# Gated long-convolution mixing with a context, then a top-2 expert layer

A Trainium2 kernel in raw Bass, and a series of changes to it. Each change is traced through the code, then its result is given.

The kernel handles sixteen batches in four groups of four. Each engine runs its own list of slots, and `due` and `unit_at` say which step of which group falls into a slot. Per head, the gpsimd engine multiplies normalised x by the context into `kv`, the tensor engine convolves the product with a Toeplitz block into one of three `Y` banks, and the vector engine weighs it; `halve` and `reduce` then sum over the rows of the head. The two `T` banks serve all `pe.transpose` calls and the skip sums in the order of `TURNS`, the experts run as high and low parts in `M`, and routing, the turned gates and the expert bias use `R`. Counting semaphores order everything across engines.

## The reference

~~~python
import numpy as np
import jax
import jax.numpy as jnp
def _softmax(x, axis=-1):
    return jax.nn.softmax(x, axis=axis)
def _gelu(x):
    return jax.nn.gelu(x, approximate=True)
def _silu(x):
    return jax.nn.silu(x)
def _sigmoid(x):
    return jax.nn.sigmoid(x)
def _layernorm(x, axis=-1, eps=1e-05):
    m = jnp.mean(x, axis=axis, keepdims=True)
    v = jnp.var(x, axis=axis, keepdims=True)
    return (x - m) / jnp.sqrt(v + eps)
def _scatter_add(tgt, idx, src, axis=0):
    return tgt.at[idx].add(src)
def _segment_sum(src, seg, n):
    return jax.ops.segment_sum(src, seg, n)
kernel_name = 'mk_flamingo_gated_d1_seqx_r8_472787'
def setup_inputs(seed: int=0):
    np.random.seed(seed)
    _w = jnp.asarray
    def _rec_inputs():
        import jax
        import jax.numpy as jnp
        _rk = jax.random.key(seed)
        x = -0.0002928 + 1 * jax.random.normal(jax.random.fold_in(_rk, 1), (16, 128, 256), jnp.float32)
        _lenS = 128 - jax.random.randint(jax.random.fold_in(_rk, 7), (16,), 0, max(1, 128 // 4) + 1, jnp.int32)
        _lenS2 = 128 - jax.random.randint(jax.random.fold_in(_rk, 8), (16,), 0, max(1, 128 // 4) + 1, jnp.int32)
        fside_S2_0 = -0.00337071 + 1.01897 * jax.random.normal(jax.random.fold_in(_rk, 11), (128,), jnp.float32)
        _ctx_2048P = jax.random.normal(jax.random.fold_in(_rk, 12), (16, 16, 256), jnp.float32)
        _ctx_2048c = jax.random.dirichlet(jax.random.fold_in(_rk, 512), 0.3 * jnp.ones((16,), jnp.float32), (16, 128))
        _ctx_2048t = jnp.einsum('bsk,bkd->bsd', _ctx_2048c, _ctx_2048P)
        _ctx_2048t = _ctx_2048t * jax.lax.rsqrt(jnp.mean(jnp.square(_ctx_2048t)) + 1e-12) * 0.953939
        ctx_2048 = 0.000675642 + 1.00031 * (_ctx_2048t + 0.3 * jax.random.normal(jax.random.fold_in(_rk, 612), (16, 128, 256), jnp.float32))
        _g = jax.random.normal(jax.random.fold_in(_rk, 9001), (2, 1), jnp.float32)
        _g = jnp.sign(_g) * jnp.maximum(jnp.abs(_g), 1.0) + (_g == 0) * 1.0
        g_xattn = _g[0]
        g_ffn = _g[1]
        return (x, fside_S2_0, ctx_2048, g_xattn, g_ffn)
    x, fside_S2_0, ctx_2048, g_xattn, g_ffn = _rec_inputs()
    def _L0_xattn_setup():
        import jax, jax.numpy as jnp
        import numpy as np
        key = jax.random.key(seed)
        ks = jax.random.split(key, 5)
        B, D, L, NH = (2, 128, 256, 8)
        H = D // NH
        return {'v': jax.random.normal(ks[0], (B, D, L), jnp.float32), 'k': jax.random.normal(ks[1], (H, L), jnp.float32) * 0.1, 'bias': jax.random.normal(ks[2], (D,), jnp.float32), 'x1': jax.random.normal(ks[3], (B, D, L), jnp.float32), 'x2': jax.random.normal(ks[4], (B, D, L), jnp.float32), 'num_heads': NH}
    _L0_xattn_all = _L0_xattn_setup()
    _L0_xattn_in = {k: v for k, v in _L0_xattn_all.items() if k in ('k',)}
    del _L0_xattn_all
    def _L0_ffn_setup():
        import jax, jax.numpy as jnp
        import numpy as np
        K_TOP = 2
        key = jax.random.key(seed)
        k0, k1, k2 = jax.random.split(key, 3)
        B, S, D, E, F = (4, 256, 256, 8, 256)
        x = jax.random.normal(k0, (B, S, D), dtype=jnp.float32)
        Wr = jax.random.normal(k1, (D, E), dtype=jnp.float32) * 0.02
        We = jax.random.normal(k2, (E, D, F), dtype=jnp.float32) * 0.02
        be = jnp.zeros((E, F), dtype=jnp.float32)
        return {'x': x, 'Wr': Wr, 'We': We, 'be': be}
    _L0_ffn_all = _L0_ffn_setup()
    _L0_ffn_in = {k: v for k, v in _L0_ffn_all.items() if k in ('Wr', 'We', 'be')}
    del _L0_ffn_all
    return {'x': x, 'fside_S2_0': fside_S2_0, 'ctx_2048': ctx_2048, 'g_xattn': g_xattn, 'g_ffn': g_ffn, 'L0_xattn_k': _L0_xattn_in['k'], 'L0_ffn_Wr': _L0_ffn_in['Wr'], 'L0_ffn_We': _L0_ffn_in['We'], 'L0_ffn_be': _L0_ffn_in['be']}
def reference(x, fside_S2_0, ctx_2048, g_xattn, g_ffn, L0_xattn_k, L0_ffn_Wr, L0_ffn_We, L0_ffn_be):
    import jax
    import jax.numpy as jnp
    def _L0_xattn_ref(v, k, bias, x1, x2, num_heads):
        import jax, jax.numpy as jnp
        import numpy as np
        B, D, L = v.shape
        H = D // num_heads
        fft_size = 2 * L
        vr = v.reshape(B, H, num_heads, L)
        x1r = x1.reshape(B, H, num_heads, L)
        x2r = x2.reshape(B, H, num_heads, L)
        kv = vr[:, :, :, None, :] * x2r[:, :, None, :, :]
        k_f = jnp.fft.rfft(k.astype(jnp.float32), n=fft_size)
        y = jnp.fft.irfft(jnp.fft.rfft(kv, n=fft_size) * k_f[None, :, None, None, :], n=fft_size)[..., :L]
        skip = bias.astype(jnp.float32).reshape(H, num_heads)[None, :, :, None, None]
        y = y + kv * skip
        out = jnp.einsum('bhijl,bhil->bhjl', y, x1r)
        return out.reshape(B, D, L)
    def _L0_ffn_ref(x, Wr, We, be):
        import jax, jax.numpy as jnp
        import numpy as np
        K_TOP = 2
        logits = jnp.einsum('bsd,de->bse', x, Wr)
        w, sel = jax.lax.top_k(logits, K_TOP)
        w = jax.nn.softmax(w, axis=-1)
        E = We.shape[0]
        gate = jnp.einsum('bsk,bske->bse', w, jax.nn.one_hot(sel, E, dtype=w.dtype))
        out = jnp.zeros(x.shape[:2] + (We.shape[2],), dtype=x.dtype)
        for e in range(E):
            out = out + gate[..., e:e + 1] * (jnp.einsum('bsd,df->bsf', x, We[e]) + be[e])
        return out
    x = x + jnp.tanh(g_xattn[0]) * _L0_xattn_ref(_layernorm(x, axis=-1), L0_xattn_k, fside_S2_0, ctx_2048, ctx_2048, 8)
    x = x + jnp.tanh(g_ffn[0]) * _L0_ffn_ref(_layernorm(x, axis=-1), L0_ffn_Wr, L0_ffn_We, L0_ffn_be)
    return x
_drawn_inputs = setup_inputs
def setup_inputs(seed=0):
    import zlib
    import numpy as np
    out = dict(_drawn_inputs(seed))
    spreads = {'L0_ffn_be': (0.0, 0.459)}
    factors = {}
    for name, (base, spread) in spreads.items():
        noise = np.random.default_rng([zlib.crc32(name.encode()), seed]).standard_normal(out[name].shape)
        drawn = base * np.exp(spread * noise) if base else spread * noise
        out[name] = jnp.asarray(drawn.astype(out[name].dtype))
    for name, factor in factors.items():
        out[name] = (out[name] * factor).astype(out[name].dtype)
    return out
~~~

## The kernel

This version passes the check below.

~~~python
import concourse.bass as bass
from concourse import mybir
from concourse.alu_op_type import AluOpType as ALU
from contextlib import ExitStack
F32 = mybir.dt.float32
F32R = mybir.dt.float32r
U32 = mybir.dt.uint32
ACT = mybir.ActivationFunctionType
P = 128
B, S, L = 16, 128, 256
H = 16
J = S // H
E, F = 8, 256
TOP = 2
EPS = 1e-5
BG = 4
G = B // BG
LB = L // P
PAIR = J * J
HALF = 2
BH = BG // HALF
QUADS = 4
QH = H // QUADS
UNITS = BG * E // 2
KPAD = P + L
LAG = 17
SLOTS = H + LAG + G * UNITS
KVS = 8
WCH = 8
WCW = LB * E * F // WCH
def due(slot, at, later=0):
    g, h = divmod(slot - later, H)
    return (g + at[1],) if h == at[0] and 0 <= g + at[1] < G else ()
def unit_at(slot):
    k = slot - H - LAG
    return (divmod(k, UNITS),) if 0 <= k < G * UNITS else ()
AT_STATS, AT_ROOT, AT_SCALES, AT_NORM = (0, 1), (4, 1), (6, 1), (6, 1)
AT_PRODUCTS, AT_V, AT_C, AT_SKIP, AT_TERM, AT_XT = (9, 1), (9, 1), (11, 1), (13, 1), (13, 1), (6, 0)
HALVE_LATER, REDUCE_LATER = 7, 6
AT_MIX, AT_RESIDUAL, AT_ROOT1, AT_NORM1 = (4, -1), (4, -1), (5, -1), (7, -1)
AT_XN, AT_ROUND, AT_REST = (9, -1), (9, -1), (9, -1)
AT_ROUTE, AT_TOP, AT_GATES = (12, -1), (12, -1), (13, -1)
AT_GATES_T, AT_BIAS0, AT_START0, AT_BIAS1, AT_START1 = (15, -1), (0, -2), (1, -2), (2, -2), (2, -2)
def due(slot, at, later=0):
    g, h = divmod(slot - later, H)
    return (g + at[1],) if h == at[0] and 0 <= g + at[1] < G else ()
def unit_at(slot):
    k = slot - H - LAG
    return (divmod(k, UNITS),) if 0 <= k < G * UNITS else ()
V, C, SKIP, MIX, XN = "v", "ctx", "skip", "mix", "xn"
TURNS = [(V, 0), (C, 0), (SKIP, 0)]
for _slot in range(SLOTS):
    for _kind, _at in ((MIX, AT_MIX), (XN, AT_XN), (V, AT_V), (C, AT_C), (SKIP, AT_SKIP)):
        TURNS += [(_kind, _g) for _g in due(_slot, _at)]
def turn_count(kind, g, c):
    return HALF * TURNS.index((kind, g)) + c + 1
def build(nc, x, bias, ctx_in, g_xattn, g_ffn, toep_in, wr, we, be, out):
    es = ExitStack()
    with es:
        def sb(name, shape, dt=F32):
            return es.enter_context(nc.sbuf_tensor(name, shape, dt))
        def sem(name):
            return es.enter_context(nc.semaphore(name))
        def bank(name, shape):
            return es.enter_context(nc.psum_tensor(name, shape, F32))
        ident = sb("ident", [P, P])
        head_ones = sb("head_ones", [P, P])
        toep = sb("toep", [P, H, L])
        we_f = sb("we_f", [P, LB, E, F])
        we_hi = sb("we_hi", [P, LB, E, F], F32R)
        we_lo = sb("we_lo", [P, LB, E, F], F32R)
        wr_f = sb("wr_f", [P, LB, E])
        wr_hi = sb("wr_hi", [P, LB, E], F32R)
        wr_lo = sb("wr_lo", [P, LB, E], F32R)
        be_sb = sb("be_sb", [E, F])
        bias_sb = sb("bias_sb", [P, 1])
        bias_g = sb("bias_g", [P, 1])
        g_raw = sb("g_raw", [P, 2])
        g_tanh = sb("g_tanh", [P, 2])
        g_half = sb("g_half", [P, 2])
        eps = sb("eps", [P, 1])
        iota_e = sb("iota_e", [P, E])
        x_sb = sb("x_sb", [P, B * L])
        stats = sb("stats", [P, B, 6])
        mv = sb("mv", [P, B, 2])
        sd = sb("sd", [P, B])
        rstd = sb("rstd", [P, B])
        shift = sb("shift", [P, B])
        ctx_sb = sb("ctx_sb", [P, BG, L])
        v_sb = sb("v_sb", [P, BG, L])
        w_sb = sb("w_sb", [P, BG, L])
        t_sb = sb("t_sb", [P, BG, L])
        xt_sb = sb("xt_sb", [P, BG, L])
        vT = sb("vT", [P, 2, LB, BG, S])
        cT = sb("cT", [P, 2, LB, BG, S])
        kv = sb("kv", [P, KVS, LB * BG, J, J])
        z_sb = sb("z_sb", [P, 2, QH, LB * BG, J, J])
        z4 = sb("z4", [P, 2, QH, LB * BG, J // 2, J])
        z2 = sb("z2", [P, QH, LB * BG, J // 4, J])
        mixT = sb("mixT", [P, LB * BG, H, J])
        x1 = sb("x1", [P, BG, L])
        stats1 = sb("stats1", [P, BG, 6])
        mv1 = sb("mv1", [P, BG, 2])
        sd1 = sb("sd1", [P, BG])
        rstd1 = sb("rstd1", [P, BG])
        xn = sb("xn", [P, BG, L])
        xnT_hi = sb("xnT_hi", [P, 2, BG, LB, S], F32R)
        xnT_lo = sb("xnT_lo", [P, 2, BG, LB, S], F32R)
        logits = sb("logits", [P, BG, E])
        top8 = sb("top8", [P, BG, 8])
        idx8 = sb("idx8", [P, BG, 8], U32)
        idxf = sb("idxf", [P, BG, TOP])
        diff = sb("diff", [P, BG])
        tdiff = sb("tdiff", [P, BG])
        wts = sb("wts", [P, BG, TOP])
        gk = sb("gk", [P, TOP, BG, E])
        gate = sb("gate", [P, 2, BG, E])
        gateT = sb("gateT", [E, BG, S])
        acc = sb("acc", [P, 2, BG, F])
        Y = [bank(f"Y{n}", [P, LB * BG, PAIR]) for n in range(3)]
        M = [bank(f"M{n}", [P, 2, F]) for n in range(2)]
        T = [bank(f"T{n}", [P, 4, P]) for n in range(2)]
        R = bank("R", [P, 512])
        x_in, ctx_s = [sem(f"x_loaded{g}") for g in range(G)], sem("ctx_loaded")
        toep_s = [sem(f"toep_loaded{q}") for q in range(QUADS)]
        we_in, small_in, g_in = sem("we_loaded"), sem("small_loaded"), sem("gains_loaded")
        ident0, ident_s = sem("ident_zeroed"), sem("ident_ready")
        ones0, ones1, ones_s = sem("ones_filled"), sem("ones_cut"), sem("head_ones_ready")
        iota_s, eps_s, tanh_s, gains_s = sem("iota_ready"), sem("eps_ready"), sem("tanh_ready"), sem("gains_ready")
        we_hi_s, we_lo_s = sem("we_hi_ready"), sem("we_lo_ready")
        wr_hi_s, wr_lo_s = sem("wr_hi_ready"), sem("wr_lo_ready")
        stats_s, mv_s, sd_s = sem("stats_ready"), sem("mean_var_ready"), sem("sd_ready")
        rstd_s, shift_s = sem("rstd_ready"), sem("shift_ready")
        v_s, w_s, t_s, xt_s = sem("v_ready"), sem("w_ready"), sem("bias_term_ready"), sem("xt_ready")
        turn_s = sem("turn_ready")
        vcT_s = sem("vT_cT_ready")
        kv_s, y_s, z_s = sem("kv_ready"), sem("y_ready"), sem("z_ready")
        z4_s, z2_s, mixT_s = sem("z4_ready"), sem("z2_ready"), sem("mixT_ready")
        x1_s, stats1_s, mv1_s = sem("x1_ready"), sem("stats1_ready"), sem("mean_var1_ready")
        sd1_s, rstd1_s, xn_s = sem("sd1_ready"), sem("rstd1_ready"), sem("xn_ready")
        xhi_s, xlo_s = sem("xnT_hi_ready"), sem("xnT_lo_ready")
        logit_s, lcopy_s, top_s, idx_s = sem("logits_ready"), sem("logits_copied"), sem("top_ready"), sem("index_ready")
        idxf_s, diff_s, tdiff_s, wts_s = sem("idxf_ready"), sem("diff_ready"), sem("tdiff_ready"), sem("weights_ready")
        gk_s, gate_s = sem("gate_parts_ready"), sem("gate_ready")
        gT_s, gTc_s, zb_s = sem("gateT_in_psum"), sem("gateT_ready"), sem("expert_bias_ready")
        start_s, acc_s, add_s = sem("acc_started"), sem("acc_half_added"), sem("unit_added")
        m_s = sem("unit_ready")
        out_s = [[sem(f"out_stored{n}_{b}") for b in range(BG)] for n in range(2)]
        def after(eng, s, n):
            if n > 0:
                eng.wait_ge(s, n)
        def half(t, c):
            return t[:, BH * c:BH * (c + 1)].rearrange("p b l -> p (b l)")
        def piece(t, n):
            return t[:].rearrange("p n e f -> p (n e f)")[:, WCW * n:WCW * (n + 1)]
        block = es.enter_context(nc.Block())
        @block.sync
        def _(sp):
            def load_x(g):
                sp.dma_start(x_sb[:, g * BG * L:(g + 1) * BG * L].rearrange("p (b l) -> p b l", l=L),
                             x[g * BG:(g + 1) * BG].rearrange("b s l -> s b l")).then_inc(x_in[g], 16)
            def load_ctx(g):
                after(sp, t_s, HALF * g)
                sp.dma_start(ctx_sb[:], ctx_in[g * BG:(g + 1) * BG].rearrange("b s l -> s b l")).then_inc(ctx_s, 16)
            def load_toep(q):
                sp.dma_start(toep[:, QH * q:QH * (q + 1), :], toep_in[:, QH * q:QH * (q + 1), :]).then_inc(toep_s[q], 16)
            load_x(0)
            load_ctx(0)
            load_toep(0)
            load_toep(1)
            load_x(1)
            load_toep(2)
            load_toep(3)
            for n in range(LB):
                sp.dma_start(we_f[:, n], we[:, P * n:P * (n + 1)].rearrange("e p f -> p e f")).then_inc(we_in, 16)
            for g in range(2, G):
                load_x(g)
            load_ctx(1)
            for slot in range(SLOTS):
                for g in due(slot, AT_TERM, 2):
                    if g + 1 < G:
                        load_ctx(g + 1)
                for g, u in unit_at(slot):
                    if u % (UNITS // BG) == UNITS // BG - 1:
                        b = u // (UNITS // BG)
                        sp.wait_ge(add_s, UNITS * g + u + 1)
                        sp.dma_start(out[g * BG + b], acc[:, g % 2, b, :]).then_inc(out_s[g % 2][b], 16)
            for g in (G - 2, G - 1):
                for b in range(BG):
                    sp.wait_ge(out_s[g % 2][b], 16 * (g // 2 + 1))
        @block.gpsimd
        def _(pool):
            pool.memset(ident[:], 0.0).then_inc(ident0, 1)
            pool.wait_ge(ident0, 1)
            pool.affine_select(out=ident[:], in_=ident[:], compare_op=ALU.not_equal, fill=1.0, base=0,
                               pattern=[[-1, P]], channel_multiplier=1).then_inc(ident_s, 1)
            pool.memset(head_ones[:], 1.0).then_inc(ones0, 1)
            pool.wait_ge(ones0, 1)
            pool.affine_select(out=head_ones[:], in_=head_ones[:], compare_op=ALU.is_ge, fill=0.0, base=0,
                               pattern=[[-J, H], [0, J]], channel_multiplier=1).then_inc(ones1, 1)
            pool.wait_ge(ones1, 1)
            pool.affine_select(out=head_ones[:], in_=head_ones[:], compare_op=ALU.is_ge, fill=0.0, base=J - 1,
                               pattern=[[J, H], [0, J]], channel_multiplier=-1).then_inc(ones_s, 1)
            pool.iota(iota_e[:], [[1, E]], base=0, channel_multiplier=0,
                      allow_small_or_imprecise_dtypes=True).then_inc(iota_s, 1)
            def pairs(g, h):
                if h == 0:
                    pool.wait_ge(vcT_s, 4 * g + 4)
                after(pool, y_s, H * g + h - KVS + 1)
                s = slice(J * h, J * (h + 1))
                vi = vT[:, g % 2, :, :, s].rearrange("p n b i -> p (n b) i").unsqueeze(3).broadcast_to([P, LB * BG, J, J])
                cj = cT[:, g % 2, :, :, s].rearrange("p n b i -> p (n b) i").unsqueeze(2).broadcast_to([P, LB * BG, J, J])
                pool.tensor_tensor(kv[:, h % KVS], vi, cj, ALU.mult).then_inc(kv_s, 1)
            def halve(g, q):
                pool.wait_ge(z_s, H * g + QH * (q + 1))
                after(pool, z2_s, QUADS * g + q - 1)
                z = z_sb[:, q % 2].rearrange("p h n i j -> p (h n) (i j)")
                o = z4[:, q % 2].rearrange("p h n i j -> p (h n) (i j)")
                pool.tensor_tensor(o, z[:, :, 0:PAIR // 2], z[:, :, PAIR // 2:], ALU.add).then_inc(z4_s, 1)
            def add_bias_term(g, c):
                pool.wait_ge(t_s, HALF * g + c + 1)
                after(pool, x1_s, HALF * g)
                pool.tensor_tensor(half(xt_sb, c), x_sb[:, (g * BG + BH * c) * L:(g * BG + BH * (c + 1)) * L],
                                   half(t_sb, c), ALU.add).then_inc(xt_s, 1)
            for slot in range(G * H + HALVE_LATER):
                g, h = divmod(slot, H)
                if g < G:
                    pairs(g, h)
                for q in range(QUADS):
                    for p in due(slot, (QH * q, 0), HALVE_LATER):
                        halve(p, q)
                for c in range(HALF):
                    for p in due(slot, AT_XT, c):
                        add_bias_term(p, c)
        @block.scalar
        def _(act):
            act.dma_start(g_raw[:, 0:1], g_xattn.partition_broadcast(P)).then_inc(g_in, 16)
            act.dma_start(g_raw[:, 1:2], g_ffn.partition_broadcast(P)).then_inc(g_in, 16)
            act.dma_start(bias_sb[:], bias.rearrange("(s o) -> s o", o=1)).then_inc(g_in, 16)
            act.dma_start(wr_f[:], wr.rearrange("(n p) e -> p n e", p=P)).then_inc(small_in, 16)
            act.dma_start(be_sb[:], be).then_inc(small_in, 16)
            act.wait_ge(g_in, 48)
            act.activation(g_tanh[:], g_raw[:], ACT.Tanh).then_inc(tanh_s, 1)
            def root(g):
                o = slice(BG * g, BG * (g + 1))
                act.wait_ge(eps_s, 1)
                act.wait_ge(mv_s, BG * (g + 1))
                act.activation(sd[:, o], mv[:, o, 1], ACT.Sqrt, bias=eps[:]).then_inc(sd_s, 1)
            def normalise(g):
                act.wait_ge(shift_s, g + 1)
                if g > 0:
                    act.wait_ge(turn_s, turn_count(V, g - 1, 1))
                    act.wait_ge(w_s, HALF * g)
                for b in range(BG):
                    n = g * BG + b
                    act.activation(v_sb[:, b], x_sb[:, n * L:(n + 1) * L], ACT.Identity,
                                   bias=shift[:, n:n + 1], scale=rstd[:, n:n + 1]).then_inc(v_s, 1)
            def keep(kind, dst, g, c):
                act.wait_ge(turn_s, turn_count(kind, g, c))
                after(act, kv_s, H * (g - 1))
                after(act, z_s, H * (g - 1))
                act.activation(dst[:, g % 2, :, BH * c:BH * (c + 1), :],
                               T[c][:].rearrange("p (n b) s -> p n b s", n=LB), ACT.Copy).then_inc(vcT_s, 1)
            def root1(g, c):
                o = slice(BH * c, BH * (c + 1))
                act.wait_ge(mv1_s, BG * g + BH * (c + 1))
                after(act, rstd1_s, HALF * g)
                act.activation(sd1[:, o], mv1[:, o, 1], ACT.Sqrt, bias=eps[:]).then_inc(sd1_s, 1)
            def round_xn(g, c):
                act.wait_ge(turn_s, turn_count(XN, g, c))
                after(act, m_s, UNITS * (g - 1))
                act.activation(xnT_hi[:, g % 2, BH * c:BH * (c + 1)].rearrange("p b n s -> p (b n) s"), T[c][:],
                               ACT.Copy).then_inc(xhi_s, 1)
            def logistic(g):
                act.wait_ge(diff_s, g + 1)
                act.activation(tdiff[:], diff[:], ACT.Tanh, scale=0.5).then_inc(tdiff_s, 1)
            def keep_gates(g):
                act.wait_ge(gT_s, g + 1)
                after(act, zb_s, HALF * g)
                act.activation(gateT[:], R[0:E, :].rearrange("e (b s) -> e b s", b=BG), ACT.Copy).then_inc(gTc_s, 1)
            root(0)
            normalise(0)
            for kind, dst in ((V, vT), (C, cT)):
                for c in range(HALF):
                    keep(kind, dst, 0, c)
            for slot in range(SLOTS):
                for g in due(slot, AT_ROOT1):
                    root1(g, 0)
                    root1(g, 1)
                for g in due(slot, AT_ROOT):
                    root(g)
                for g in due(slot, AT_NORM):
                    normalise(g)
                for g in due(slot, AT_ROUND):
                    round_xn(g, 0)
                    round_xn(g, 1)
                for g in due(slot, AT_TOP):
                    logistic(g)
                for g in due(slot, AT_V):
                    keep(V, vT, g, 0)
                    keep(V, vT, g, 1)
                for g in due(slot, AT_C):
                    keep(C, cT, g, 0)
                    keep(C, cT, g, 1)
                for g in due(slot, AT_GATES_T):
                    keep_gates(g)
                if slot == 0:
                    act.wait_ge(we_in, 16 * LB)
                    for n in range(WCH):
                        act.activation(piece(we_hi, n), piece(we_f, n), ACT.Copy).then_inc(we_hi_s, 1)
                    act.wait_ge(small_in, 32)
                    act.activation(wr_hi[:], wr_f[:], ACT.Copy).then_inc(wr_hi_s, 1)
        @block.tensor
        def _(pe):
            pe.wait_ge(ident_s, 1)
            def claim(kind, g, c):
                n = TURNS.index((kind, g)) - 1
                if n >= 0:
                    before, p = TURNS[n]
                    if before == V:
                        pe.wait_ge(vcT_s, 4 * p + c + 1)
                    elif before == C:
                        pe.wait_ge(vcT_s, 4 * p + HALF + c + 1)
                    elif before == SKIP:
                        pe.wait_ge(t_s, HALF * p + c + 1)
                    elif before == MIX:
                        pe.wait_ge(x1_s, HALF * p + c + 1)
                    else:
                        pe.wait_ge(xlo_s, HALF * p + c + 1)
            def turn4(c, blocks):
                for n, block_ in enumerate(blocks):
                    last = pe.transpose(T[c][:, n, :], block_, ident[:])
                last.then_inc(turn_s, 1)
            def transpose_v(g, c):
                pe.wait_ge(v_s, BG * g + BH * (c + 1))
                claim(V, g, c)
                turn4(c, [v_sb[:, b, P * n:P * (n + 1)] for n in range(LB) for b in range(BH * c, BH * (c + 1))])
            def transpose_c(g, c):
                pe.wait_ge(ctx_s, 16 * (g + 1))
                claim(C, g, c)
                turn4(c, [ctx_sb[:, b, P * n:P * (n + 1)] for n in range(LB) for b in range(BH * c, BH * (c + 1))])
            def sum_heads(g, c):
                if g == 0:
                    pe.wait_ge(ones_s, 1)
                pe.wait_ge(w_s, HALF * g + c + 1)
                claim(SKIP, g, c)
                pe.matmul(T[c][:].rearrange("p n s -> p (n s)"), head_ones[:], half(w_sb, c),
                          start=True, stop=True).then_inc(turn_s, 1)
            def conv(g, h):
                if g == 0 and h % QH == 0:
                    pe.wait_ge(toep_s[h // QH], 16)
                pe.wait_ge(kv_s, H * g + h + 1)
                after(pe, z_s, H * g + h - 2)
                y = Y[(H * g + h) % 3][:].rearrange("p n q -> p (n q)")
                m = kv[:, h % KVS].rearrange("p n i j -> p (n i j)")
                lower = BG * PAIR
                pe.matmul(y, toep[:, h, 0:P], m, start=True, stop=False)
                pe.matmul(y[:, lower:], toep[:, h, P:L], m[:, 0:lower], start=False, stop=True).then_inc(y_s, 1)
            def unit(g, u):
                b, e = u // (E // 2), 2 * (u % (E // 2))
                if g == 0 and u == 0:
                    pe.wait_ge(we_lo_s, WCH)
                after(pe, add_s, UNITS * g + u - 1)
                o = M[u % 2][:]
                for n in range(LB):
                    pe.matmul(o, xnT_hi[:, g % 2, b, n], we_hi[:, n, e:e + 2], start=(n == 0), stop=False)
                    pe.matmul(o, xnT_hi[:, g % 2, b, n], we_lo[:, n, e:e + 2], start=False, stop=False)
                    last = pe.matmul(o, xnT_lo[:, g % 2, b, n], we_hi[:, n, e:e + 2], start=False, stop=(n == LB - 1))
                last.then_inc(m_s, 1)
            def transpose_mix(g, c):
                pe.wait_ge(mixT_s, QUADS * (g + 1))
                claim(MIX, g, c)
                turn4(c, [mixT[:, n * BG + b].rearrange("p h j -> p (h j)")
                                     for b in range(BH * c, BH * (c + 1)) for n in range(LB)])
            def transpose_xn(g, c):
                pe.wait_ge(xn_s, BG * g + BH * (c + 1))
                claim(XN, g, c)
                turn4(c, [xn[:, b, P * n:P * (n + 1)] for b in range(BH * c, BH * (c + 1)) for n in range(LB)])
            def route(g):
                if g == 0:
                    pe.wait_ge(wr_lo_s, 1)
                pe.wait_ge(xlo_s, HALF * (g + 1))
                after(pe, start_s, HALF * g)
                for b in range(BG):
                    terms = [(x_, w_, n) for n in range(LB) for x_ in (xnT_hi, xnT_lo) for w_ in (wr_hi, wr_lo)]
                    for t, (x_, w_, n) in enumerate(terms):
                        last = pe.matmul(R[:, E * b:E * (b + 1)], x_[:, g % 2, b, n], w_[:, n], start=(t == 0), stop=(t == len(terms) - 1))
                last.then_inc(logit_s, 1)
            def transpose_gates(g):
                pe.wait_ge(gate_s, g + 1)
                for b in range(BG):
                    last = pe.matmul(R[0:E, S * b:S * (b + 1)], gate[:, g % 2, b], ident[:], start=True, stop=True)
                last.then_inc(gT_s, 1)
            def expert_bias(g, c):
                if g == 0:
                    pe.wait_ge(small_in, 32)
                pe.wait_ge(gTc_s, g + 1)
                after(pe, start_s, HALF * g + c)
                for b in range(BH):
                    last = pe.matmul(R[:, F * b:F * (b + 1)], gateT[:, BH * c + b], be_sb[:], start=True, stop=True)
                last.then_inc(zb_s, 1)
            for turn in (transpose_v, transpose_c, sum_heads):
                for c in range(HALF):
                    turn(0, c)
            for slot in range(SLOTS):
                g, h = divmod(slot, H)
                if g < G:
                    conv(g, h)
                for at, turn in ((AT_MIX, transpose_mix), (AT_XN, transpose_xn), (AT_V, transpose_v), (AT_C, transpose_c),
                                 (AT_SKIP, sum_heads)):
                    for p in due(slot, at):
                        turn(p, 0)
                        turn(p, 1)
                for p in due(slot, AT_ROUTE):
                    route(p)
                for p in due(slot, AT_GATES_T):
                    transpose_gates(p)
                for p in due(slot, AT_BIAS0):
                    expert_bias(p, 0)
                for p in due(slot, AT_BIAS1):
                    expert_bias(p, 1)
                for p, u in unit_at(slot):
                    unit(p, u)
        @block.vector
        def _(dve):
            dve.memset(eps[:], EPS).then_inc(eps_s, 1)
            def row_stats(b):
                dve.bn_stats(stats[:, b], x_sb[:, L * b:L * (b + 1)]).then_inc(stats_s, 1)
                dve.wait_ge(stats_s, b + 1)
                dve.bn_aggr(mv[:, b], stats[:, b]).then_inc(mv_s, 1)
            def scales(g):
                o = slice(BG * g, BG * (g + 1))
                dve.wait_ge(sd_s, g + 1)
                dve.reciprocal(rstd[:, o], sd[:, o]).then_inc(rstd_s, 1)
                dve.wait_ge(rstd_s, g + 1)
                dve.scalar_tensor_tensor(out=shift[:, o], in0=mv[:, o, 0], scalar=-1.0, in1=rstd[:, o],
                                         op0=ALU.mult, op1=ALU.mult).then_inc(shift_s, 1)
            def products(g, c):
                dve.wait_ge(ctx_s, 16 * (g + 1))
                dve.wait_ge(v_s, BG * g + BH * (c + 1))
                if g > 0:
                    dve.wait_ge(turn_s, turn_count(SKIP, g - 1, c))
                dve.scalar_tensor_tensor(out=half(w_sb, c), in0=half(v_sb, c), scalar=bias_g[:], in1=half(ctx_sb, c),
                                         op0=ALU.mult, op1=ALU.mult).then_inc(w_s, 1)
            def bias_term(g, c):
                dve.wait_ge(turn_s, turn_count(SKIP, g, c))
                after(dve, xt_s, HALF * (g - 1) + c + 1)
                dve.tensor_tensor(half(t_sb, c), T[c][:].rearrange("p n s -> p (n s)"),
                                  half(ctx_sb, c), ALU.mult).then_inc(t_s, 1)
            def weigh(g, h):
                dve.wait_ge(y_s, H * g + h + 1)
                q = h // QH
                if h % QH == 0:
                    after(dve, z4_s, QUADS * g + q - 1)
                ci = cT[:, g % 2, :, :, J * h:J * (h + 1)].rearrange("p n b i -> p (n b) i").unsqueeze(3)
                dve.tensor_tensor(z_sb[:, q % 2, h % QH], Y[(H * g + h) % 3][:].rearrange("p n (i j) -> p n i j", i=J),
                                  ci.broadcast_to([P, LB * BG, J, J]), ALU.mult).then_inc(z_s, 1)
            def reduce(g, q):
                dve.wait_ge(z4_s, QUADS * g + q + 1)
                after(dve, mixT_s, QUADS * g + q)
                z = z4[:, q % 2].rearrange("p h n i j -> p (h n) (i j)")
                dve.tensor_tensor(z2[:].rearrange("p h n i j -> p (h n) (i j)"), z[:, :, 0:2 * J], z[:, :, 2 * J:],
                                  ALU.add).then_inc(z2_s, 1)
                dve.wait_ge(z2_s, QUADS * g + q + 1)
                if q == 0 and g > 0:
                    dve.wait_ge(turn_s, turn_count(MIX, g - 1, 1))
                a, b = (z2[:, :, :, i].rearrange("p h n j -> p n h j") for i in range(2))
                dve.tensor_tensor(mixT[:, :, QH * q:QH * (q + 1)], a, b, ALU.add).then_inc(mixT_s, 1)
            def residual(g, c):
                dve.wait_ge(turn_s, turn_count(MIX, g, c))
                dve.wait_ge(xt_s, HALF * g + c + 1)
                after(dve, start_s, HALF * g)
                dve.scalar_tensor_tensor(out=half(x1, c), in0=T[c][:].rearrange("p n s -> p (n s)"),
                                         scalar=g_tanh[:, 0:1], in1=half(xt_sb, c), op0=ALU.mult, op1=ALU.add).then_inc(x1_s, 1)
            def row_stats1(g, c):
                dve.wait_ge(x1_s, HALF * g + c + 1)
                for b in range(BH * c, BH * (c + 1)):
                    dve.bn_stats(stats1[:, b], x1[:, b]).then_inc(stats1_s, 1)
                for b in range(BH * c, BH * (c + 1)):
                    dve.wait_ge(stats1_s, BG * g + b + 1)
                    dve.bn_aggr(mv1[:, b], stats1[:, b]).then_inc(mv1_s, 1)
            def normalise1(g, c):
                o = slice(BH * c, BH * (c + 1))
                dve.wait_ge(sd1_s, HALF * g + c + 1)
                dve.reciprocal(rstd1[:, o], sd1[:, o]).then_inc(rstd1_s, 1)
                dve.wait_ge(rstd1_s, HALF * g + c + 1)
                if g > 0:
                    dve.wait_ge(turn_s, turn_count(XN, g - 1, c))
                for b in range(BH * c, BH * (c + 1)):
                    dve.tensor_scalar(xn[:, b], x1[:, b], mv1[:, b, 0:1], rstd1[:, b:b + 1],
                                      ALU.subtract, ALU.mult).then_inc(xn_s, 1)
            def rest_xn(g, c):
                dve.wait_ge(xhi_s, HALF * g + c + 1)
                o = slice(BH * c, BH * (c + 1))
                dve.tensor_tensor(xnT_lo[:, g % 2, o].rearrange("p b n s -> p (b n) s"), T[c][:],
                                  xnT_hi[:, g % 2, o].rearrange("p b n s -> p (b n) s"), ALU.subtract).then_inc(xlo_s, 1)
            def top_two(g):
                dve.wait_ge(logit_s, g + 1)
                dve.tensor_copy(logits[:], R[:, 0:BG * E].rearrange("p (b e) -> p b e", b=BG)).then_inc(lcopy_s, 1)
                dve.wait_ge(lcopy_s, g + 1)
                for b in range(BG):
                    dve.max(top8[:, b], logits[:, b]).then_inc(top_s, 1)
                for b in range(BG):
                    dve.wait_ge(top_s, BG * g + b + 1)
                    dve.max_index(idx8[:, b], top8[:, b], logits[:, b]).then_inc(idx_s, 1)
                dve.tensor_tensor(diff[:], top8[:, :, 0], top8[:, :, 1], ALU.subtract).then_inc(diff_s, 1)
                dve.wait_ge(idx_s, BG * (g + 1))
                dve.tensor_copy(idxf[:], idx8[:, :, 0:TOP]).then_inc(idxf_s, 1)
            def gates(g):
                dve.wait_ge(tdiff_s, g + 1)
                for k in range(TOP):
                    dve.tensor_scalar(wts[:, :, k], tdiff[:], g_half[:, k:k + 1], g_half[:, 0:1], ALU.mult, ALU.add).then_inc(wts_s, 1)
                dve.wait_ge(idxf_s, g + 1)
                dve.wait_ge(wts_s, TOP * (g + 1))
                for b in range(BG):
                    for k in range(TOP):
                        dve.tensor_scalar(gk[:, k, b], iota_e[:], idxf[:, b, k:k + 1], wts[:, b, k:k + 1],
                                          ALU.is_equal, ALU.mult).then_inc(gk_s, 1)
                dve.wait_ge(gk_s, BG * TOP * (g + 1))
                after(dve, add_s, UNITS * (g - 1))
                dve.tensor_tensor(gate[:, g % 2], gk[:, 0], gk[:, 1], ALU.add).then_inc(gate_s, 1)
            def start(g, c):
                dve.wait_ge(zb_s, HALF * g + c + 1)
                for b in range(BH * c, BH * (c + 1)):
                    after(dve, out_s[g % 2][b], 16 * (g // 2))
                dve.tensor_tensor(half(acc[:, g % 2], c), R[:], half(x1, c), ALU.add).then_inc(start_s, 1)
            def add(g, u):
                b, e = u // (E // 2), 2 * (u % (E // 2))
                dve.wait_ge(m_s, UNITS * g + u + 1)
                dve.wait_ge(start_s, HALF * g + u // (UNITS // HALF) + 1)
                after(dve, add_s, UNITS * g + u)
                dve.scalar_tensor_tensor(out=acc[:, g % 2, b], in0=M[u % 2][:, 0], scalar=gate[:, g % 2, b, e:e + 1], in1=acc[:, g % 2, b],
                                         op0=ALU.mult, op1=ALU.add).then_inc(acc_s, 1)
                dve.wait_ge(acc_s, UNITS * g + u + 1)
                dve.scalar_tensor_tensor(out=acc[:, g % 2, b], in0=M[u % 2][:, 1], scalar=gate[:, g % 2, b, e + 1:e + 2], in1=acc[:, g % 2, b],
                                         op0=ALU.mult, op1=ALU.add).then_inc(add_s, 1)
            dve.wait_ge(x_in[0], 16)
            for b in range(BG):
                row_stats(b)
            dve.wait_ge(tanh_s, 1)
            dve.tensor_tensor(bias_g[:], bias_sb[:], g_tanh[:, 0:1], ALU.mult).then_inc(gains_s, 1)
            for k, sign in enumerate((0.5, -0.5)):
                dve.tensor_scalar(g_half[:, k:k + 1], g_tanh[:, 1:2], sign, None, ALU.mult).then_inc(gains_s, 1)
            scales(0)
            dve.wait_ge(gains_s, 3)
            for step in (products, bias_term):
                for c in range(HALF):
                    step(0, c)
            for slot in range(SLOTS):
                g, h = divmod(slot, H)
                if g < G:
                    weigh(g, h)
                for b in range(BG):
                    for p in due(slot, AT_STATS, b):
                        if b == 0:
                            dve.wait_ge(x_in[p], 16)
                        row_stats(BG * p + b)
                for q in range(QUADS):
                    for p in due(slot, (QH * q, 0), REDUCE_LATER):
                        reduce(p, q)
                for c in range(HALF):
                    for p in due(slot, AT_RESIDUAL):
                        residual(p, c)
                    for p in due(slot, AT_RESIDUAL, c):
                        row_stats1(p, c)
                    for p in due(slot, AT_NORM1):
                        normalise1(p, c)
                for p in due(slot, AT_SCALES):
                    scales(p)
                for c in range(HALF):
                    for p in due(slot, AT_REST):
                        rest_xn(p, c)
                    for p in due(slot, AT_PRODUCTS, c):
                        products(p, c)
                    for p in due(slot, AT_TERM, c):
                        bias_term(p, c)
                for p in due(slot, AT_TOP):
                    top_two(p)
                for p in due(slot, AT_GATES):
                    gates(p)
                for p in due(slot, AT_START0):
                    start(p, 0)
                for p in due(slot, AT_START1):
                    start(p, 1)
                for p, u in unit_at(slot):
                    add(p, u)
                if 4 <= slot < 4 + 2 * WCH and slot % 2 == 0:
                    n = (slot - 4) // 2
                    dve.wait_ge(we_hi_s, n + 1)
                    dve.tensor_tensor(piece(we_lo, n), piece(we_f, n), piece(we_hi, n), ALU.subtract).then_inc(we_lo_s, 1)
                if slot == 4 + 2 * WCH:
                    dve.wait_ge(wr_hi_s, 1)
                    dve.tensor_tensor(wr_lo[:], wr_f[:], wr_hi[:], ALU.subtract).then_inc(wr_lo_s, 1)
                    dve.wait_ge(iota_s, 1)
def kernel(x, fside_S2_0, ctx_2048, g_xattn, g_ffn, L0_xattn_k, L0_ffn_Wr, L0_ffn_We, L0_ffn_be):
    import numpy as np
    import concourse.bacc as bacc
    from concourse.bass_utils import run_bass_kernel_spmd
    kpad = np.zeros((H, KPAD), np.float32)
    kpad[:, P:] = np.asarray(L0_xattn_k)
    toep = np.lib.stride_tricks.sliding_window_view(kpad, L, axis=1)[:, P:0:-1].transpose(1, 0, 2)
    arrays = {"x": x, "bias": fside_S2_0, "ctx": ctx_2048, "g_xattn": g_xattn, "g_ffn": g_ffn, "toep": toep,
              "wr": L0_ffn_Wr, "we": L0_ffn_We, "be": L0_ffn_be}
    arrays = {f"in_{n}": np.ascontiguousarray(a) for n, a in arrays.items()}
    nc = bacc.Bacc("TRN2", target_bir_lowering=False, num_devices=1)
    args = [nc.dram_tensor(n, a.shape, mybir.dt.from_np(a.dtype), kind="ExternalInput").ap() for n, a in arrays.items()]
    out = nc.dram_tensor("out_0", (B, S, F), F32, kind="ExternalOutput").ap()
    build(nc, *args, out)
    r = run_bass_kernel_spmd(nc, [arrays], core_ids=[0])
    return r.results[0]["out_0"]
~~~

## The check

Each version is built for the chip and then run in the instruction-level simulator with its race detector on. The run must end, and the outputs must be finite and agree with the reference within bounds. A version can fail by a data race (a PSUM bank conflict among them), a semaphore race, a deadlock, NaN or inf, wrong values, a read of memory that it has not written, or a refusal by the build. The simulator fills memory that was never written with NaN and refuses most reads of bytes that still belong to an earlier tile.

## Change 1, to the kernel above

~~~diff
--- before.py
+++ after.py
@@ -232,6 +232,10 @@
                 for c in range(HALF):
                     for p in due(slot, AT_XT, c):
                         add_bias_term(p, c)
+                if 1 <= slot <= WCH:
+                    n = slot - 1
+                    pool.wait_ge(we_hi_s, n + 1)
+                    pool.tensor_tensor(piece(we_lo, n), piece(we_f, n), piece(we_hi, n), ALU.subtract).then_inc(we_lo_s, 1)
         @block.scalar
         def _(act):
             act.dma_start(g_raw[:, 0:1], g_xattn.partition_broadcast(P)).then_inc(g_in, 16)
~~~

The change makes the gpsimd engine compute all `WCH` pieces of `we_lo` in slots 1 to 8, each incrementing `we_lo_s`, alongside the existing vector-engine subtraction. Two things are to be checked: whether the gpsimd and vector writes of each `we_lo` piece are ordered by some chain of waits, and whether `unit` reads `we_lo` only after the last write to it.

The gpsimd engine writes piece n in slot n + 1, and the vector engine writes it in slot 4 + 2n. The next gpsimd slot runs `pairs(0, n + 2)`, which raises `kv_s` to n + 3. The Trainium skill (GPSIMD Engine Reference) states that a core starts an instruction once its share of the one before is finished, and that completion needs all eight cores, so this count covers the piece. `conv(0, n + 2)` waits for it and raises `y_s` to n + 3, for which `weigh(0, n + 2)` waits. Since 4 + 2n is never below n + 2, every vector write follows the gpsimd write and stores the same difference. The `we_hi_s` counts come from the scalar engine's slot 0, which needs nothing from the gpsimd slots.

`unit(0, 0)` sits in slot 33 and waits for `we_lo_s` at 8, although 16 increments exist, so that count alone proves nothing. `conv(2, 1)` precedes it in that slot and waits for `z_s` at 31, raised in vector slot 30. The last vector piece is in slot 18 of a strict FIFO queue (the Trainium skill, PSUM). All writes precede the read.

Verdict: it passes the check.

Result: the version passed the check.

## Change 2, to the kernel above

~~~diff
--- before.py
+++ after.py
@@ -35,7 +35,7 @@
     k = slot - H - LAG
     return (divmod(k, UNITS),) if 0 <= k < G * UNITS else ()
 AT_STATS, AT_ROOT, AT_SCALES, AT_NORM = (0, 1), (4, 1), (6, 1), (6, 1)
-AT_PRODUCTS, AT_V, AT_C, AT_SKIP, AT_TERM, AT_XT = (9, 1), (9, 1), (11, 1), (13, 1), (13, 1), (6, 0)
+AT_PRODUCTS, AT_V, AT_C, AT_SKIP, AT_TERM, AT_XT = (9, 1), (11, 1), (13, 1), (14, 1), (14, 1), (10, 0)
 HALVE_LATER, REDUCE_LATER = 7, 6
 AT_MIX, AT_RESIDUAL, AT_ROOT1, AT_NORM1 = (4, -1), (4, -1), (5, -1), (7, -1)
 AT_XN, AT_ROUND, AT_REST = (9, -1), (9, -1), (9, -1)
@@ -43,7 +43,7 @@
 AT_GATES_T, AT_BIAS0, AT_START0, AT_BIAS1, AT_START1 = (15, -1), (0, -2), (1, -2), (2, -2), (2, -2)
 def due(slot, at, later=0):
     g, h = divmod(slot - later, H)
-    return (g + at[1],) if h == at[0] and 0 <= g + at[1] < G else ()
+    return (g + at[1],) if slot >= later and h == at[0] and 0 <= g + at[1] < G else ()
 def unit_at(slot):
     k = slot - H - LAG
     return (divmod(k, UNITS),) if 0 <= k < G * UNITS else ()
~~~

The change moves `AT_V`, `AT_C`, `AT_SKIP`, `AT_TERM` and `AT_XT` to later slots and adds `slot >= later` to the second `due`. Two things are to be checked: whether `load_ctx` is issued exactly once per group, after the last reads of `ctx_sb`, and whether every engine fills and drains the `T` banks in the order of `TURNS` without a circular wait.

`load_ctx(0)` and `load_ctx(1)` stand before the sync loop. Inside it, `due(slot, AT_TERM, 2)` gives 1, 2 and 3 at slots 16, 32 and 48; these issue `load_ctx(2)`, `load_ctx(3)` and nothing. At slot 0, slot - 2 divides into (-1, 14), which would name group 0, and `slot >= later` excludes it. Load g waits for `t_s` at 2g, hence for `bias_term(g - 1, 1)`. That step follows the SKIP turn, which waits for `w_s` and comes after the C turn, so every read of `ctx_sb` is over.

The tensor engine walks the kinds in the order that builds `TURNS`: V, C and SKIP of group 1 in slots 11, 13 and 14, MIX and XN of group 0 in 20 and 25, V of group 2 in 27. The drains are `keep` in 11 and 13, `bias_term` in 14 and 15, `residual` in 20 and `rest_xn` in 25, each ahead of the next claim. `bias_term(1, c)` also needs `xt_s` at c + 1, raised in gpsimd slots 10 and 11. `reduce` waits one gpsimd slot ahead, but `pairs` there asks only for `conv` of eight heads back. No circle forms.

Verdict: it passes the check.

Result: the version passed the check.

## Change 3, to the kernel above

~~~diff
--- before.py
+++ after.py
@@ -206,7 +206,7 @@
             def pairs(g, h):
                 if h == 0:
                     pool.wait_ge(vcT_s, 4 * g + 4)
-                after(pool, y_s, H * g + h - KVS + 1)
+                after(pool, y_s, H * g + h - 3)
                 s = slice(J * h, J * (h + 1))
                 vi = vT[:, g % 2, :, :, s].rearrange("p n b i -> p (n b) i").unsqueeze(3).broadcast_to([P, LB * BG, J, J])
                 cj = cT[:, g % 2, :, :, s].rearrange("p n b i -> p (n b) i").unsqueeze(2).broadcast_to([P, LB * BG, J, J])
~~~

The change makes `pairs` wait for a `y_s` count four higher than before, leaving the `KVS` slots of `kv` as they were. Two things are to be checked: whether the new `y_s` wait can always be met without a cycle through `conv`, `weigh`, `halve` and `reduce`, and whether each `kv` slot is overwritten only after `conv` has read it.

With n = 16g + h, `pairs` waits for `y_s` at n - 3, so for `conv` of n - 4. That `conv` needs `kv_s` at n - 3, raised four gpsimd slots earlier, and `z_s` at n - 6, raised by `weigh` of n - 7. The vector engine can stop at `reduce` in slot s = 16g + 4q + 6, which waits for `halve` in gpsimd slot s + 1. The `pairs` ahead of that `halve` asks for `y_s` at s - 2, hence for `conv` of s - 3 and `z_s` at s - 5. The `halve` asks for `z_s` at s - 2. All these `weigh` steps lie before slot s, and the turns in tensor slots up to s - 3 wait for vector steps of slots no later than their own. No path returns to the waiting step.

`pairs` and `conv` both index `h % KVS`, and 16 is a multiple of 8, so the slot for n last held n - 8. `conv` raises `y_s` on its second matmul, and matmuls complete in program order (the Trainium skill, TensorE). That read is over at `y_s` = n - 7, and the wait asks for n - 3.

Verdict: it passes the check.

Result: the version passed the check.

## Change 4, on top of change 1

~~~diff
--- before.py
+++ after.py
@@ -25,7 +25,6 @@
 KPAD = P + L
 LAG = 17
 SLOTS = H + LAG + G * UNITS
-KVS = 8
 WCH = 8
 WCW = LB * E * F // WCH
 def due(slot, at, later=0):
@@ -36,7 +35,7 @@
     return (divmod(k, UNITS),) if 0 <= k < G * UNITS else ()
 AT_STATS, AT_ROOT, AT_SCALES, AT_NORM = (0, 1), (4, 1), (6, 1), (6, 1)
 AT_PRODUCTS, AT_V, AT_C, AT_SKIP, AT_TERM, AT_XT = (9, 1), (9, 1), (11, 1), (13, 1), (13, 1), (6, 0)
-HALVE_LATER, REDUCE_LATER = 7, 6
+AT_LAST_HALVE, AT_LAST_REDUCE = (0, -1), (1, -1)
 AT_MIX, AT_RESIDUAL, AT_ROOT1, AT_NORM1 = (4, -1), (4, -1), (5, -1), (7, -1)
 AT_XN, AT_ROUND, AT_REST = (9, -1), (9, -1), (9, -1)
 AT_ROUTE, AT_TOP, AT_GATES = (12, -1), (12, -1), (13, -1)
@@ -93,7 +92,7 @@
         xt_sb = sb("xt_sb", [P, BG, L])
         vT = sb("vT", [P, 2, LB, BG, S])
         cT = sb("cT", [P, 2, LB, BG, S])
-        kv = sb("kv", [P, KVS, LB * BG, J, J])
+        kv = sb("kv", [P, 4, LB * BG, J, J])
         z_sb = sb("z_sb", [P, 2, QH, LB * BG, J, J])
         z4 = sb("z4", [P, 2, QH, LB * BG, J // 2, J])
         z2 = sb("z2", [P, QH, LB * BG, J // 4, J])
@@ -206,11 +205,11 @@
             def pairs(g, h):
                 if h == 0:
                     pool.wait_ge(vcT_s, 4 * g + 4)
-                after(pool, y_s, H * g + h - KVS + 1)
+                after(pool, y_s, H * g + h - 3)
                 s = slice(J * h, J * (h + 1))
                 vi = vT[:, g % 2, :, :, s].rearrange("p n b i -> p (n b) i").unsqueeze(3).broadcast_to([P, LB * BG, J, J])
                 cj = cT[:, g % 2, :, :, s].rearrange("p n b i -> p (n b) i").unsqueeze(2).broadcast_to([P, LB * BG, J, J])
-                pool.tensor_tensor(kv[:, h % KVS], vi, cj, ALU.mult).then_inc(kv_s, 1)
+                pool.tensor_tensor(kv[:, h % 4], vi, cj, ALU.mult).then_inc(kv_s, 1)
             def halve(g, q):
                 pool.wait_ge(z_s, H * g + QH * (q + 1))
                 after(pool, z2_s, QUADS * g + q - 1)
@@ -222,12 +221,12 @@
                 after(pool, x1_s, HALF * g)
                 pool.tensor_tensor(half(xt_sb, c), x_sb[:, (g * BG + BH * c) * L:(g * BG + BH * (c + 1)) * L],
                                    half(t_sb, c), ALU.add).then_inc(xt_s, 1)
-            for slot in range(G * H + HALVE_LATER):
+            for slot in range(G * H + 1):
                 g, h = divmod(slot, H)
                 if g < G:
                     pairs(g, h)
                 for q in range(QUADS):
-                    for p in due(slot, (QH * q, 0), HALVE_LATER):
+                    for p in due(slot, (QH * (q + 1) + 1, 0) if q < QUADS - 1 else AT_LAST_HALVE):
                         halve(p, q)
                 for c in range(HALF):
                     for p in due(slot, AT_XT, c):
@@ -356,7 +355,7 @@
                 pe.wait_ge(kv_s, H * g + h + 1)
                 after(pe, z_s, H * g + h - 2)
                 y = Y[(H * g + h) % 3][:].rearrange("p n q -> p (n q)")
-                m = kv[:, h % KVS].rearrange("p n i j -> p (n i j)")
+                m = kv[:, h % 4].rearrange("p n i j -> p (n i j)")
                 lower = BG * PAIR
                 pe.matmul(y, toep[:, h, 0:P], m, start=True, stop=False)
                 pe.matmul(y[:, lower:], toep[:, h, P:L], m[:, 0:lower], start=False, stop=True).then_inc(y_s, 1)
@@ -560,7 +559,7 @@
                             dve.wait_ge(x_in[p], 16)
                         row_stats(BG * p + b)
                 for q in range(QUADS):
-                    for p in due(slot, (QH * q, 0), REDUCE_LATER):
+                    for p in due(slot, (QH * (q + 1) + 2, 0) if q < QUADS - 1 else AT_LAST_REDUCE):
                         reduce(p, q)
                 for c in range(HALF):
                     for p in due(slot, AT_RESIDUAL):
@@ -588,11 +587,7 @@
                     start(p, 1)
                 for p, u in unit_at(slot):
                     add(p, u)
-                if 4 <= slot < 4 + 2 * WCH and slot % 2 == 0:
-                    n = (slot - 4) // 2
-                    dve.wait_ge(we_hi_s, n + 1)
-                    dve.tensor_tensor(piece(we_lo, n), piece(we_f, n), piece(we_hi, n), ALU.subtract).then_inc(we_lo_s, 1)
-                if slot == 4 + 2 * WCH:
+                if slot == 4:
                     dve.wait_ge(wr_hi_s, 1)
                     dve.tensor_tensor(wr_lo[:], wr_f[:], wr_hi[:], ALU.subtract).then_inc(wr_lo_s, 1)
                     dve.wait_ge(iota_s, 1)
~~~

The change cuts `kv` to four slots, reschedules `halve` and `reduce`, drops the vector engine's `we_lo` work and moves `wr_lo` to slot 4. Two things are to be checked: whether `halve` and `reduce` run once per quad, in order, with waits that can be met, and whether `pairs` overwrites each `kv` slot only after `conv` has read it.

`halve` of quads 0 to 2 stands in gpsimd slots 16g + 5, 16g + 9 and 16g + 13, and quad 3 in slot 16g + 16; the last of these, slot 64, lies inside `range(G * H + 1)`. `reduce` stands in vector slots 16g + 6, 16g + 10, 16g + 14 and 16g + 17. That is sixteen of each, in quad order. `halve` waits for `z_s` at 16g + 4(q + 1), raised in vector slot 16g + 4q + 3, which is at least one slot earlier. `reduce` waits for a `z4_s` raised in the gpsimd slot before its own. `transpose_mix` asks for `mixT_s` at 4(g + 1) in slot 16g + 20, after the last `reduce`.

With n = 16g + h, `pairs` and `conv` both use `h % 4`, so the slot last held n - 4. `conv` of n - 4 raises `y_s` to n - 3 on its second matmul, which is exactly the count awaited.

The gpsimd engine alone now raises `we_lo_s`, to 8 over slots 1 to 8, the count `unit` needs. `wr_lo` in slot 4 waits for `wr_hi_s` from the scalar engine's slot 0, and `route` waits for `wr_lo_s`.

Verdict: it passes the check.

Result: the version passed the check.

## Change 5, on top of change 3

~~~diff
--- before.py
+++ after.py
@@ -210,7 +210,7 @@
                 s = slice(J * h, J * (h + 1))
                 vi = vT[:, g % 2, :, :, s].rearrange("p n b i -> p (n b) i").unsqueeze(3).broadcast_to([P, LB * BG, J, J])
                 cj = cT[:, g % 2, :, :, s].rearrange("p n b i -> p (n b) i").unsqueeze(2).broadcast_to([P, LB * BG, J, J])
-                pool.tensor_tensor(kv[:, h % KVS], vi, cj, ALU.mult).then_inc(kv_s, 1)
+                pool.tensor_tensor(kv[:, h % 4], vi, cj, ALU.mult).then_inc(kv_s, 1)
             def halve(g, q):
                 pool.wait_ge(z_s, H * g + QH * (q + 1))
                 after(pool, z2_s, QUADS * g + q - 1)
~~~

The change makes `pairs` write its product to `kv[:, h % 4]` instead of `kv[:, h % KVS]`. Two things are to be checked: whether the `y_s` wait in `pairs` covers the last read of the slot it overwrites, and whether `conv` reads for every head the `kv` slot that `pairs` wrote for that head.

With n = 16g + h, `pairs` writes slot h % 4 and waits for `y_s` at n - 3, so `conv` has finished through n - 4. `conv` reads slot h % 8. The last read of the slot being overwritten is therefore `conv` of n - 4 when h % 8 is 4 or more, and `conv` of n - 8 otherwise. The wait covers both; `pairs(0, 4)`, for example, overwrites slot 0 once `y_s` is 1, when `conv(0, 0)` has read it.

For heads 0 to 3 the two indices agree. For head 4, `pairs(0, 4)` stores its product in slot 0 and raises `kv_s` to 5. `conv(0, 4)` waits for `kv_s` at 5, passes, and takes `kv[:, h % KVS]`, which is slot 4, as its moving operand. `kv` has eight slots, and its only writer is the `tensor_tensor` in `pairs`, which now reaches slots 0 to 3. The semaphore orders the two steps in time, but they name different bytes.

The first matmul of `conv(0, 4)` thus reads part of `kv` that no instruction has written. A chip would give wrong values as well, since the products of heads 4 to 7 and 12 to 15 are never convolved.

Verdict: it reads memory that it has not written, or goes out of bounds.

Result: the version read memory that it had not written, or went out of bounds.

~~~text
RuntimeError: Attempt to read data for sbuf tensor kv (id: 36) accessed memory that's uninitialized
~~~
